# Decoder layer with self-attention, latent-context attention and feed-forward network

A Trainium2 kernel in raw Bass, and a series of changes to it. Each change is traced through the code, then its result is given.

The kernel runs 32 attention units, four head groups for each of four batches in a self-attention layer and then a cross-attention layer, followed by a feed-forward loop over the batches. PE does the projections and scores with operands split into a high and a low `F32R` part, ACT makes most of the high parts and the exponentials, DVE and Pool make the low parts, norms and sums, and SP moves data through `scratch`. The order of work in each unit comes from place numbers sorted when the kernel is built. Counting semaphores such as `g_full`, `g_high` and `g_done` order the engines, and Pool also waits on its own `consts` where its instructions touch the same partitions through different Q7 cores.

## The inputs

The reference program's inputs, by name, type and shape:

~~~text
x: float32 [4, 512, 512]
ctx_512: float32 [4, 1601, 128]
L0_attn_wq: float32 [512, 512]
L0_attn_bq: float32 [512]
L0_attn_wk: float32 [512, 512]
L0_attn_bk: float32 [512]
L0_attn_wv: float32 [512, 512]
L0_attn_bv: float32 [512]
L0_attn_wo: float32 [512, 512]
L0_attn_bo: float32 [512]
L0_xattn_Wq: float32 [512, 512]
L0_xattn_Wkv_expand: float32 [1024, 128]
L0_xattn_Wout: float32 [512, 512]
L0_ffn_proj1: float32 [2048, 512]
L0_ffn_proj1_bias: float32 [2048]
L0_ffn_proj2: float32 [512, 2048]
L0_ffn_proj2_bias: float32 [512]
L0_ffn_gate_w: float32 [512, 8]
~~~

## The kernel

This version passes the check below. Parts that the changes do not touch are left out, as marked.

~~~python
from contextlib import ExitStack
import concourse.bass as bass
from concourse import mybir
F32 = mybir.dt.float32
F32R = mybir.dt.float32r
BF16 = mybir.dt.bfloat16
ALU = mybir.AluOpType
ACT = mybir.ActivationFunctionType
AX = mybir.AxisListType
P = 128
BATCH = 4
SEQ = 512
DIM = 512
HEAD = 32
LATENT = 128
HIDDEN = 2048
KT = DIM // P
GROUPS = 4
HPG = 4
SELF, CROSS = 0, 1
WQ, WK, WV, WO = range(4)
WKV2, WO2, WQ2 = 0, 1, 2
CTX_SLICE = 2
CHUNKS = HIDDEN // P
CHUNK = 2 * DIM
CHUNK_ORDER = [6, 7, 4, 5, 0, 1, 2, 3] + list(range(8, CHUNKS))
STACK = 3 * HEAD
SCALE = float(HEAD) ** -0.5
EPS = 1e-5
MASKED = -1e30
EARLY = 6
FIRST_UPS = 4
CHUNKS_AHEAD = EARLY - FIRST_UPS
SMALL = 5
DMA = 16
UNITS = 2 * BATCH * GROUPS
FIRST_CROSS = BATCH * GROUPS
LAST = 2 * BATCH - 1
STACKED = 4 * DMA
STORED = 2 * DMA
def layer_of(u):
    return CROSS if u >= FIRST_CROSS else SELF
def queries(u, k):
    return k * P if layer_of(u) == CROSS else 0
def keys(u, q):
    return (q + 1) * P if layer_of(u) == CROSS else SEQ
T_FILLS = {SELF: [(k, h, 1) for k in range(KT) for h in range(HPG)],
           CROSS: [(k, h, heads) for k, heads in ((0, 1), (1, 1), (2, 2), (3, 4)) for h in range(0, HPG, heads)]}
S_FILLS = {SELF: [(q, h, 1) for h in range(HPG) for q in range(KT)],
           CROSS: [(q, h, heads) for q, heads in ((0, 4), (1, 2), (2, 1), (3, 1)) for h in range(0, HPG, heads)]}
def fills_before(u):
    cross = max(u - FIRST_CROSS, 0)
    return (u - cross) * len(T_FILLS[SELF]) + cross * len(T_FILLS[CROSS])
def fills_until(u, k, h):
    return fills_before(u) + 1 + [k == a and first <= h < first + heads
                                  for a, first, heads in T_FILLS[layer_of(u)]].index(True)
ADD_HEADS = {SELF: 1, CROSS: 2}
def adds_before(u):
    cross = max(u - FIRST_CROSS, 0)
    return (u - cross) * 2 * HPG + cross * (HPG + HPG // ADD_HEADS[CROSS])
def adds_until(u, k, h):
    return adds_before(u) + (h + 1 if k == 1 else HPG + h // ADD_HEADS[layer_of(u)] + 1)
GENERAL = [6, 7]
FIRST_PIECES, AFTER_TURN = (0.5, 16.8), 3
T_BANKS = [2, 3]
TAIL = 1
FIRST_RAW = 12
CONSTS = 13
CHUNK_PLACES = [(25, (10.0, 12.0)), (26, (10.0, 12.0)), (28, (7.0, 10.0)), (28, (16.0, 20.0)), (29, (10.0, 12.0)),
                (30, (10.0, 12.0))]
PLACES = {
    SELF: dict(body=(31.0, 17.5, 17.5, 28.5), scores=((0.0, 0.6), (2.6, 0.7), (5.8, 0.9), (9.6, 0.8)),
               values=((6.1, 6.2, 10.3, 14.0), (6.1, 6.2, 10.2, 13.7), (6.1, 6.2, 10.2, 13.7), (6.1, 6.2, 13.9, 14.0)),
               max_first=4.4, q=(0.2, 5.3), k=(4.4, 9.0), rest=8.4, stats=0.5, output=5.2),
    CROSS: dict(body=(22.5, 11.5, 11.5, 14.5), scores=((0.0, 0.6), (2.4, 0.6), (5.6, 0.9), (9.0, 0.6)),
                values=((4.6, 5.7, 9.8, 12.3), (4.6, 5.7, 9.8, 12.3), (4.6, 5.7, 9.8, 12.3), (4.6, 5.7, 12.2, 12.3)),
                max_first=4.2, q=(0.2, 4.2), k=(4.2, 6.0), rest=7.7, stats=0.5, output=3.6),
}
def spread(items, first, last):
    step = (last - first) / max(len(items), 1)
    return [(first + (i + 0.5) * step, item) for i, item in enumerate(items)]
def first_order():
    pieces = [(what, which, k) for what, which in (("K", 1), ("V", 2), ("V", 3), ("Q", 2), ("K", 2)) for k in range(KT)]
    work = spread(pieces[:-AFTER_TURN], *FIRST_PIECES) + [(19.0, item) for item in pieces[-AFTER_TURN:]]
    work = [(place, *item) for place, item in work] + [(17.0, "turn", 0, 0)]
    work += [(float(j), "max", j, 0) for j in range(len(S_FILLS[SELF]))]
    return sorted(work, key=lambda item: item[0])
# ... lines 88 to 133 left out
def pieces_of(what, which):
    cross = which >= BATCH if what == "V" else layer_of(which) == CROSS
    return 1 if cross and what != "Q" else KT
def use_of(u, what, which, piece):
    b = u // GROUPS
    if what in ("Q", "K"):
        return (what, which), piece == 0, piece == pieces_of(what, which) - 1
    if what == "V":
        return (what, b + 1, which), piece == 0, piece == pieces_of(what, b + 1) - 1
    if what == "Wo":
        return (what, b - 1, which), piece == 0, piece == GROUPS - 1
    if what == "xT":
        return (what, b + 1, which), True, True
    return None, False, False
PROLOGUE = [("xT", 0, t) for t in range(KT)] + [("Q", 0), ("K", 0), ("V", 0, 0), ("V", 0, 1), ("Q", 1)]
EPILOGUE = [("Wo", LAST, t) for t in range(KT)]
PE_ORDER = {u: pe_order(u) for u in range(-1, UNITS)}
def act_order(u):
    places = PLACES[layer_of(u)]
    work = []
    for place, what, which, piece in PE_ORDER[u]:
        _, _, last = use_of(u, what, which, piece)
        if what in ("scores", "turn"):
            work.append((place, what, which))
        elif last and what in ("Q", "K", "xT"):
            work.append((place + 0.2, what, which))
    if u > 0:
        work.append((places["output"], "output", u - 1))
    return sorted(work, key=lambda item: item[0])
def dve_order(u):
    b, g = divmod(u, GROUPS)
    places = PLACES[layer_of(u)]
    work = []
    for place, what, which, piece in PE_ORDER[u]:
        _, _, last = use_of(u, what, which, piece)
        if what == "max":
            work.append((place, what, which))
        elif what == "sums":
            work.append((place + 0.2, "divide", 0))
        elif last:
            work.append((place + (0.9 if what in ("Q", "K", "xT") else 0.3), what, which))
        if what == "xT":
            work.append((place - (2.5 if which < 2 else 1.5), "norm", which))
    if u >= 0 and g == GROUPS - 1 and b < LAST:
        work += [(places["stats"] + t * 0.1, "stats", t) for t in range(KT)] + [(places["stats"] + 0.5, "moments", 0)]
    return sorted(work, key=lambda item: item[0])
ACT_ORDER = {u: act_order(u) for u in range(-1, UNITS)}
DVE_ORDER = {u: dve_order(u) for u in range(-1, UNITS)}
def bank_uses():
    full = PROLOGUE + [use_of(u, *item[1:])[0] for u in range(-1, UNITS) for item in PE_ORDER[u]
                       if use_of(u, *item[1:])[2]] + EPILOGUE
# ... lines 185 to 191 left out
USES, FULL, DONE, HIGHS = bank_uses()
BANK = {name: GENERAL[n % 2] for n, name in enumerate(USES)}
def decoder_layer(nc, x, ctxT, wT, bq, bk, bv, bo, wq2T, wkv2T, wo2T, p1T, b1, p2T, b2, out, scratch):
# ... lines 195 to 197 left out
    with ctx:
        def sem(name):
            return ctx.enter_context(nc.semaphore(name))
        def sb(name, shape, dt, scope=ctx):
            return scope.enter_context(nc.sbuf_tensor(name, shape, dt))
# ... lines 203 to 223 left out
        WH = sb("WH", [P, 4, KT, DIM], F32R, attn)
        stackQ = sb("stackQ", [P, 2, HPG, SEQ], F32R, attn)
        stackK = sb("stackK", [P, 2, HPG, SEQ], F32R, attn)
        WL = sb("WL", [P, 4, KT, DIM], F32R, attn)
        PT = sb("PT", [P, 8, SEQ], F32, attn)
# ... lines 229 to 231 left out
        V = sb("V", [P, KT, DIM], F32, attn)
# ... lines 233 to 235 left out
        FH = sb("FH", [P, CHUNKS, CHUNK], F32R, ffn)
        FL = sb("FL", [P, CHUNKS, CHUNK], F32R, ffn)
# ... lines 238 to 245 left out
        bv_b, bo_b = raw[:, 0:DIM], raw[:, DIM:CHUNK]
        stH, stL = (stage[:, 0, :], stage[:, 2, :]), (stage[:, 1, :], stage[:, 3, :])
        PS = ctx.enter_context(nc.psum_tensor("PS", [P, 8, 512], F32))
        S_BANK, T_BANK, O_BANK, R_BANK, G_BANK = 0, 2, 4, 5, 6
        ACC_BANK, H_BANK = 0, 4
        x_loaded = [sem("x_loaded0"), sem("x_loaded1")]
        x_rest_loaded = [sem(f"x_rest_loaded{b}") for b in range(1, BATCH)]
        stored = [sem("q_stored"), sem("k_stored")]
        small_loaded = sem("small_loaded")
        w_loaded = [sem(f"w_loaded{m}") for m in range(4)]
        consts = sem("consts")
        wH_ready = sem("wH_ready")
        w_ready = sem("w_ready")
# ... lines 259 to 301 left out
        out_stored = sem("out_stored")
        def G(name):
            return PS[:, BANK[name], :]
        def xn(b, t):
            if not isinstance(b, int) or b > 2 * BATCH:
                return xnf[:, t % 2, :]
            return P_sum[:, t, :] if b == 0 else PT[:, t % 2, :]
        def F(t):
            return PS[:, G_BANK + t % 2, :]
        def residual(row):
            return x_res[:, bass.ds(row, 1), :].rearrange("p o n -> p (o n)")
        def row_of(b):
            return b % BATCH * KT
        def H(b, i):
            first = isinstance(b, int) and b == 0 and i < FIRST_UPS
            return PS[:, ACC_BANK + i if first else H_BANK + i % 2, :]
        def fraw(i):
            return (raw, raw2)[i % 2][:, :]
        def ctx_slice(j):
            return CTX_SLICE + j % 2
        def half(n):
            return raw[:, n % 2 * DIM:n % 2 * DIM + DIM]
        def chunk_sources(j):
            return [(KT, p1T.rearrange("(k p) n -> p k n", p=P)[:, :, j * P:(j + 1) * P]), (None, p2T[j * P:(j + 1) * P, :])]
        def pieces(buf, split):
            return buf.rearrange("p (k n) -> p k n", k=split) if split else buf
        Q_LAST, K_LAST = ("Q", FIRST_CROSS - 1), ("K", FIRST_CROSS - 1)
        RAW = []
        def weight(unit, place, src, m, k, last):
            RAW.append((unit, place, None, src, WH[:, m, k, :], WL[:, m, k, :], last))
        for k in range(KT):
            weight(FIRST_RAW, (0.7, 2.0, 8.0, 8.8)[k], wq2T[k * P:(k + 1) * P, :], WQ2, k, ("V", BATCH - 1, KT - 1))
        for k in range(2):
            weight(FIRST_RAW, (19.0, 20.5)[k], wkv2T[:, k * DIM:(k + 1) * DIM], WKV2, k, Q_LAST)
        CTX = {0: len(RAW)}
        weight(FIRST_RAW, 28.0, ctxT[0, :, 0:SEQ], WKV2, ctx_slice(0), Q_LAST)
        for k in range(KT):
            weight(FIRST_RAW + max(k, 1), (10.0, 14.0, 14.0, 14.0)[k], wo2T[k * P:(k + 1) * P, :], WO2, k, K_LAST)
        for j in range(1, BATCH):
            CTX[j] = len(RAW)
            weight(FIRST_CROSS + 4 * (j - 1), 10.0, ctxT[j, :, 0:SEQ], WKV2, ctx_slice(j),
                   Q_LAST if j < 2 else ("K", FIRST_CROSS + 4 * (j - 2) + 3))
        FIRST_CHUNK = len(RAW)
# ... lines 345 to 347 left out
                unit, places = CHUNK_PLACES[i]
                cols = slice(h * DIM, (h + 1) * DIM)
                RAW.append((unit, places[h], split, src, FH[:, j, cols], FL[:, j, cols],
                            (("Wo", BATCH - 1, KT - 1), ("Q", UNITS - 1), ("K", UNITS - 1))[i // 2]))
        RAW_TOTAL = len(RAW)
        assert RAW == sorted(RAW, key=lambda entry: entry[:2])
        def raws_of(u, first=0.0, last=99.0):
            return [n for n in range(RAW_TOTAL) if RAW[n][0] == u and first <= RAW[n][1] < last]
        block = ctx.enter_context(nc.Block())
        @block.sync
        def _(sp):
            for t in (0, 2):
                sp.dma_start(x_res[:, t:t + 2, :], x_t[0, :, t:t + 2, :]).then_inc(x_loaded[t // 2], DMA)
            for m, buf in ((WQ, PT[:, 0:4, :]), (WK, PT[:, 4:8, :]), (WV, V[:, :, :])):
                sp.dma_start(buf, wT[m].rearrange("(k p) n -> p k n", p=P)).then_inc(w_loaded[m], DMA)
            sp.wait_ge(wqo_ready, KT)
            sp.dma_start(PT[:, 0:4, :], wT[WO].rearrange("(k p) n -> p k n", p=P)).then_inc(w_loaded[WO], DMA)
            def store_parts(u, is_k):
                sp.wait_ge(g_done, DONE["QK"[is_k], u] + 1)
                for part in range(2):
                    sp.dma_start(scratch[int(is_k), u % 2, part],
                                 stage[:, 2 * is_k + part, :].bitcast(F32)).then_inc(stored[int(is_k)], DMA)
            def load_stacks(u):
                par = u % 2
                if u >= 2:
                    sp.wait_ge(t_full, fills_before(u - 1))
                for is_k, stack in ((0, stackQ), (1, stackK)):
                    sp.wait_ge(stored[is_k], (u + 1) * STORED)
                    pair, single = (HEAD, 0) if is_k else (0, 2 * HEAD)
                    sp.dma_start(stack[pair:pair + 2 * HEAD, par, :, :].bitcast(F32),
                                 scratch[is_k, par].rearrange("s r h n -> (s r) h n")).then_inc(stack_in[par], DMA)
                    sp.dma_start(stack[single:single + HEAD, par, :, :].bitcast(F32),
                                 scratch[is_k, par, 0]).then_inc(stack_in[par], DMA)
            for u in range(2):
                store_parts(u, False)
                store_parts(u, True)
                load_stacks(u)
                for b in (1,) if u == 0 else range(2, BATCH):
                    sp.dma_start(x_res[:, b * KT:(b + 1) * KT, :], x_t[b]).then_inc(x_rest_loaded[b - 1], DMA)
            store_parts(2, False)
            store_parts(2, True)
            for u in range(UNITS):
                if u + 2 < UNITS:
                    load_stacks(u + 2)
                if u + 3 < UNITS:
                    store_parts(u + 3, False)
                    store_parts(u + 3, True)
            sp.wait_ge(g_full, FULL["Wo", LAST, KT - 1] + 1)
            sp.dma_start(b2_b[:, :], b2).then_inc(b2_loaded, DMA)
            for i in range(EARLY, CHUNKS):
                if i == EARLY + 1:
                    sp.wait_ge(raw_split, RAW_TOTAL)
                elif i > EARLY + 1:
                    sp.wait_ge(fw_ready, i - 1 - EARLY)
                for h, (split, src) in enumerate(chunk_sources(CHUNK_ORDER[i])):
                    sp.dma_start(pieces(fraw(i)[:, h * DIM:(h + 1) * DIM], split), src).then_inc(fw_loaded[i % 2], DMA)
            with sp.Fori(0, BATCH - 1) as b:
                sp.wait_ge(y_done, b * KT + KT)
                sp.dma_start(out_t[bass.ds(b, 1)].rearrange("o p t n -> (o p) t n"),
                             x_res[:, bass.ds(b * KT, KT), :]).then_inc(out_stored, DMA)
            for t in range(KT):
                row = (BATCH - 1) * KT + t
                sp.wait_ge(y_done, row + 1)
                sp.dma_start(out_t[BATCH - 1, :, t, :], x_res[:, row, :]).then_inc(out_stored, DMA)
            sp.wait_ge(out_stored, DMA * (BATCH - 1 + KT))
        @block.gpsimd
        def _(pool):
            pool.memset(ident[:, :], 0.0).then_inc(ident_ready, 1)
            pool.wait_ge(ident_ready, 1)
            pool.affine_select(out=ident[:, :], in_=ident[:, :], compare_op=ALU.not_equal, fill=1.0,
                               base=0, pattern=[[-1, P]], channel_multiplier=1).then_inc(ident_ready, 1)
            pool.memset(mhalf[:, :], -0.5).then_inc(consts, 1)
            pool.memset(epsc[:, :], EPS).then_inc(consts, 1)
            pool.memset(ones[:, :], 1.0).then_inc(consts, 1)
            pool.memset(identb[:, :], 0.0).then_inc(consts, 1)
            pool.memset(mask_qk[:, :], 0.0).then_inc(consts, 1)
            pool.memset(mask_kq[:, :], 0.0).then_inc(consts, 1)
            pool.wait_ge(consts, 6)
            pool.affine_select(out=identb[:, :], in_=identb[:, :], compare_op=ALU.not_equal, fill=1.0,
                               base=0, pattern=[[-1, P]], channel_multiplier=1).then_inc(consts, 1)
            pool.affine_select(out=mask_qk[:, :], in_=mask_qk[:, :], compare_op=ALU.is_ge, fill=MASKED,
                               base=0, pattern=[[-1, P]], channel_multiplier=1).then_inc(consts, 1)
            pool.affine_select(out=mask_kq[:, :], in_=mask_kq[:, :], compare_op=ALU.is_ge, fill=MASKED,
                               base=0, pattern=[[1, P]], channel_multiplier=-1).then_inc(consts, 1)
            def later_consts():
                pool.memset(m_cols[:, :, :], 0.0).then_inc(consts, 1)
                pool.wait_ge(consts, CONSTS - 3)
                pool.memset(stackK[STACK:STACK + HPG, :, :, :].bitcast(F32), 0.0).then_inc(consts, 1)
                for par in range(2):
                    rows = stackK[STACK:STACK + HPG, par, :, :]
                    pool.wait_ge(consts, CONSTS - 2 + par)
                    pool.affine_select(out=rows, in_=rows.bitcast(F32), compare_op=ALU.not_equal, fill=-1.0,
                                       base=0, pattern=[[-1, HPG], [0, SEQ]], channel_multiplier=1).then_inc(consts, 1)
                pool.wait_ge(consts, CONSTS)
            def low_weight(m, buf, k):
                pool.wait_ge(wH_ready, m * KT + k + 1)
                pool.tensor_tensor(WL[:, m, k, :], buf[:, k, :], WH[:, m, k, :].bitcast(F32),
                                   ALU.subtract).then_inc(wqo_ready, 1)
            def root(b):
                pool.wait_ge(mv_done, b * KT + KT)
                pool.tensor_tensor(veps[:, :], mv[:, :, 1], epsc[:, :], ALU.add).then_inc(veps_done, 1)
                pool.wait_ge(veps_done, b + 1)
                pool.tensor_tensor(rstd[:, :], veps[:, :], mhalf[:, :], ALU.pow).then_inc(rstd_done, 1)
            def add_bo(b, t):
                pool.wait_ge(xn_done, b * KT + (t + 1))
                tile = residual(b * KT + t)
                pool.tensor_tensor(tile, tile, bo_b, ALU.add).then_inc(bo_added, 1)
            def load_raw(n):
                if n >= 2:
                    pool.wait_ge(raw_split, n - 1)
                _, _, split, src, _, _, _ = RAW[n]
                pool.dma_start(pieces(half(n), split), src).then_inc(raw_loaded[n % 2], DMA)
            def low_raw(n):
                _, _, _, _, high, low, _ = RAW[n]
                pool.wait_ge(raw_high, n + 1)
                pool.tensor_tensor(low, half(n), high.bitcast(F32), ALU.subtract).then_inc(raw_split, 1)
                if n + 2 < RAW_TOTAL:
                    load_raw(n + 2)
            def low_output(u):
                pool.wait_ge(oH_done, u + 1)
                pool.tensor_tensor(oTL[:, u % GROUPS, :], oT[:, :], oTH[:, u % GROUPS, :].bitcast(F32),
                                   ALU.subtract).then_inc(oL_done, 1)
            def add_probabilities(u, k, h):
                heads = ADD_HEADS[layer_of(u)] if k == 2 else 1
                pool.wait_ge(p_ready, fills_until(u, k, h + heads - 1))
                if k == 1:
                    if h == HPG - 1 and u:
                        pool.wait_ge(oL_done, u)
                    pool.tensor_tensor(P_sum[:, h, :], PT[:, h, :], PT[:, 4 + h, :], ALU.add).then_inc(p_added, 1)
                else:
                    if h == 0:
                        pool.wait_ge(p_added, adds_until(u, 1, HPG - 1))
                    q0 = queries(u, k)
                    sums = P_sum[:, h:h + heads, q0:SEQ]
                    pool.tensor_tensor(sums, sums, PT[:, h:h + heads, q0:SEQ], ALU.add).then_inc(p_added, 1)
            root(0)
            for k in range(KT):
                low_weight(WQ, PT[:, 0:4, :], k)
            later_consts()
            for k in range(KT):
                low_weight(WO, PT[:, 0:4, :], k)
            pool.wait_ge(small_loaded, DMA * SMALL)
            for t in range(KT):
                add_bo(0, t)
            for u in range(UNITS):
                b, g = divmod(u, GROUPS)
                if u == FIRST_CROSS:
                    pool.wait_ge(p_used, FIRST_CROSS * KT)
                    pool.memset(PT[:, 4:8, 0:P], 0.0).then_inc(zeroed, 1)
                    pool.wait_ge(zeroed, 1)
                for n in raws_of(u, 0.0, 3.0):
                    low_raw(n)
                for h in range(HPG):
                    if u and h == 2:
                        low_output(u - 1)
                    add_probabilities(u, 1, h)
                for n in raws_of(u, 3.0, 9.0):
                    low_raw(n)
                for h in range(0, HPG, ADD_HEADS[layer_of(u)]):
                    add_probabilities(u, 2, h)
                for n in raws_of(u, 9.0, 99.0):
                    low_raw(n)
                if u == FIRST_RAW - 1:
                    pool.wait_ge(g_done, DONE["V", BATCH - 1, KT - 1] + 1)
                    pool.wait_ge(bo_added, BATCH * KT)
                    load_raw(0)
                    load_raw(1)
# ... lines 515 to 522 left out
            def ffn_norm(b):
                root(b + 2 * BATCH)
                for t in range(KT):
                    pool.wait_ge(xn_done, b * KT + (2 * BATCH * KT + t + 1))
                    tile = residual(b * KT + t)
                    pool.tensor_tensor(tile, tile, b2_b[:, :], ALU.add).then_inc(b2_added, 1)
            pool.wait_ge(b2_loaded, DMA)
            for t in range(KT):
                pool.wait_ge(xn_done, 2 * BATCH * KT + t + 1)
                pool.tensor_tensor(x_res[:, t, :], x_res[:, t, :], b2_b[:, :], ALU.add).then_inc(b2_added, 1)
            with pool.Fori(1, BATCH) as b:
                ffn_norm(b)
        @block.scalar
        def _(act):
            for dst, src in ((bqc[:, :], bq), (bkc[:, :], bk), (bv_b, bv), (bo_b, bo), (b1c[:, :], b1)):
                act.dma_start(dst, src).then_inc(small_loaded, DMA)
            def high_weight(m, buf):
                act.wait_ge(w_loaded[m], DMA)
                for k in range(KT):
                    nc.scalar.activation(WH[:, m, k, :], buf[:, k, :], ACT.Copy).then_inc(wH_ready, 1)
            def high_xT(b, t):
                name = "xT", b, t
                act.wait_ge(g_full, FULL[name] + 1)
                nc.scalar.activation(xTH[:, :, t * P:(t + 1) * P],
                                     G(name).rearrange("p (k n) -> p k n", k=KT), ACT.Copy).then_inc(g_high, 1)
            def high_QK(u, is_k):
                name = "QK"[is_k], u
                act.wait_ge(g_full, FULL[name] + 1)
                if u:
                    act.wait_ge(stored[int(is_k)], u * STORED)
                if layer_of(u) == SELF:
                    bias = (bkc if is_k else bqc)[:, u % GROUPS:u % GROUPS + 1]
                    nc.scalar.activation(stH[is_k], G(name), ACT.Identity, bias=bias).then_inc(g_high, 1)
                else:
                    nc.scalar.activation(stH[is_k], G(name), ACT.Copy).then_inc(g_high, 1)
            def high_output(u):
                b, g = divmod(u, GROUPS)
                act.wait_ge(o_done, u + 1)
                if g == 0 and b:
                    act.wait_ge(g_full, FULL["Wo", b - 1, KT - 1] + 1)
                nc.scalar.activation(oTH[:, g, :], oT[:, :], ACT.Copy).then_inc(oH_done, 1)
            def high_raw(n):
                _, _, _, _, high, _, last = RAW[n]
                act.wait_ge(g_full, FULL[last] + 1)
                act.wait_ge(raw_loaded[n % 2], DMA * (n // 2 + 1))
                nc.scalar.activation(high, half(n), ACT.Copy).then_inc(raw_high, 1)
            def copy_max(u):
                act.wait_ge(m_full, u + 1)
                rows = PS[STACK:STACK + HPG, S_BANK, :].unsqueeze(1).broadcast_to([HPG, 2, SEQ])
                for h in (0, 2):
                    nc.scalar.activation(stackQ[STACK:STACK + HPG, u % 2, h:h + 2, :], rows, ACT.Copy).then_inc(m_copied, 1)
# ... lines 574 to 582 left out
                act.wait_ge(t_full, n + 1)
                q0, slot = queries(u, k), (4 * k + h) % 8
                width = SEQ - q0
                nc.scalar.activation(PT[:, slot:slot + heads, q0:SEQ],
                                     PS[:, T_BANK + n % 2, 0:heads * width].rearrange("p (h n) -> p h n", h=heads),
                                     ACT.Exp, scale=SCALE).then_inc(p_ready, 1)
            high_xT(0, 0)
            high_xT(0, 1)
            high_weight(WQ, PT[:, 0:4, :])
            high_xT(0, 2)
            high_xT(0, 3)
            high_weight(WK, PT[:, 4:8, :])
            act.wait_ge(small_loaded, DMA * SMALL)
            high_QK(0, False)
            high_weight(WV, V)
            high_QK(0, True)
            high_weight(WO, PT[:, 0:4, :])
            high_QK(1, False)
            for u in range(-1, UNITS):
                b = u // GROUPS
                if u == 0:
                    act.wait_ge(wqo_ready, 2 * KT)
                raws = [(RAW[n][1], "raw", n) for n in raws_of(u)]
                for _, what, which in sorted(ACT_ORDER[u] + raws, key=lambda item: item[0]):
# ... lines 607 to 618 left out
            def high_fT(b, t):
                act.wait_ge(f_full, b * KT + (t - (KT - 1)))
                nc.scalar.activation(xTH[:, :, t * P:(t + 1) * P],
                                     F(t).rearrange("p (k n) -> p k n", k=KT), ACT.Copy).then_inc(f_high, 1)
# ... lines 623 to 629 left out
            def high_chunk(i):
                act.wait_ge(fw_loaded[i % 2], DMA * 2 * ((i - EARLY) // 2 + 1))
                nc.scalar.activation(FH[:, CHUNK_ORDER[i], :], fraw(i), ACT.Copy).then_inc(fwH_ready, 1)
            for i in range(CHUNKS):
# ... lines 634 to 650 left out
        def _(pe):
            def product(dst, wH, wL, mH, mL, first, last):
                nc.tensor.matmul(dst, wH, mH, start=first, stop=False)
                nc.tensor.matmul(dst, wH, mL, start=False, stop=False)
                return nc.tensor.matmul(dst, wL, mH, start=False, stop=last)
            def take_bank(name):
                n = FULL[name]
                if n >= 2:
                    pe.wait_ge(g_done, DONE[USES[n - 2]] + 1)
            def transpose_x(b, t):
                name = "xT", b, t
                take_bank(name)
                pe.wait_ge(xn_done, b * KT + (t + 1))
                for k in range(KT):
                    mm = nc.tensor.transpose(G(name)[:, k * P:(k + 1) * P], xn(b, t)[:, k * P:(k + 1) * P], ident[:, :])
                mm.then_inc(g_full, 1)
            def project_QK(u, is_k, pieces=range(KT)):
                name = "QK"[is_k], u
                b, g = divmod(u, GROUPS)
                cross = layer_of(u) == CROSS
                small = cross and is_k
                m = WQ2 if cross else WK if is_k else WQ
                cols = slice(g * P, (g + 1) * P)
                if 0 in pieces:
                    take_bank(name)
                    if g == 0:
                        pe.wait_ge(g_done, DONE["xT", b, KT - 1] + 1)
                        if small:
                            pe.wait_ge(raw_split, CTX[b - BATCH] + 1)
                        elif u == FIRST_CROSS:
                            pe.wait_ge(raw_split, KT)
                if small:
                    at = ctx_slice(b - BATCH)
                    product(G(name), WH[:, WKV2, 0, cols], WL[:, WKV2, 0, cols],
                            WH[:, WKV2, at, :], WL[:, WKV2, at, :], True, True).then_inc(g_full, 1)
                    return
                for k in pieces:
                    mm = product(G(name), WH[:, m, k, cols], WL[:, m, k, cols], xTH[:, k, :], xTL[:, k, :],
                                 k == 0, k == KT - 1)
                if KT - 1 in pieces:
                    mm.then_inc(g_full, 1)
# ... lines 692 to 762 left out
            def transpose_max(u):
                pe.wait_ge(s_done, fills_before(u + 1))
                for q in range(KT):
                    mm = nc.tensor.transpose(PS[0:STACK + HPG, S_BANK, q * P:(q + 1) * P], m_cols[:, q, :], ident[:, :])
                mm.then_inc(m_full, 1)
            def four_heads(dst, q0, lhs, rhs, first, last):
                for h in range(HPG):
                    mm = nc.tensor.matmul(PS[h * HEAD:(h + 1) * HEAD, dst, q0:SEQ], lhs(h), rhs(h),
                                          start=first, stop=last)
                return mm
# ... lines 773 to 784 left out
            def sum_rows(u):
# ... lines 786 to 788 left out
                four_heads(R_BANK, q0, lambda h: ones[:, :], lambda h: PT[:, 4 + h, q0:SEQ],
                           False, True).then_inc(p_used, 1)
            def transpose_f(b, t):
                if isinstance(b, int) and b == 1 and t < 2:
# ... lines 793 to 830 left out
                    mm = product(PS[:, ACC_BANK + t, :], hidH[:, i % 2, rows], hidL[:, i % 2, rows],
                                 FH[:, j, DIM:CHUNK], FL[:, j, DIM:CHUNK], i == 0, i == CHUNKS - 1)
                mm.then_inc(h_used, 1)
            pe.wait_ge(ident_ready, 2)
            for t in range(KT):
                transpose_x(0, t)
            for k in range(KT):
                pe.wait_ge(wqo_ready, k + 1)
                project_QK(0, False, (k,))
            pe.wait_ge(w_ready, KT)
            project_QK(0, True)
            pe.wait_ge(w_ready, 2 * KT)
            project_V(0, 0)
            project_V(0, 1)
            project_QK(1, False)
            pe.wait_ge(consts, CONSTS)
            for u in range(-1, UNITS):
                b = u // GROUPS
                for _, what, which, piece in PE_ORDER[u]:
# ... lines 850 to 867 left out
                    else:
                        up(0, which, (piece,))
            def ffn_batch(b, first, last):
                for i in range(FIRST_UPS if first else 0, CHUNKS):
                    up(b, i)
# ... lines 873 to 892 left out
        def _(dve):
            def low_weight(m, buf, k):
                dve.wait_ge(wH_ready, m * KT + k + 1)
                nc.vector.tensor_tensor(WL[:, m, k, :], buf[:, k, :], WH[:, m, k, :].bitcast(F32),
                                        ALU.subtract).then_inc(w_ready, 1)
            def norm_stats(t, first_row):
                nc.vector.bn_stats(stats[:, t, :], residual(first_row + t)).then_inc(stats_done, 1)
            def norm_aggregate(b):
                dve.wait_ge(stats_done, b * KT + KT)
                nc.vector.memset(spare[:, :], 0.0).then_inc(spare_done, 1)
                for t in range(KT):
                    nc.vector.bn_aggr(mv[:, t, :], stats[:, t, :]).then_inc(mv_done, 1)
            def norm_moments(b, first_row):
                for t in range(KT):
                    norm_stats(t, first_row)
                norm_aggregate(b)
            def first_moments():
                for t in range(KT):
                    if t % 2 == 0:
                        dve.wait_ge(x_loaded[t // 2], DMA)
                    norm_stats(t, 0)
                norm_aggregate(0)
            def normed(b, t, first_row):
                if t == 0:
                    dve.wait_ge(rstd_done, b + 1)
                if isinstance(b, int) and 0 < b <= 2 * BATCH and t >= 2:
                    dve.wait_ge(g_full, FULL["xT", b, t - 2] + 1)
                if isinstance(b, int) and 0 < b <= 2 * BATCH and t == 0:
                    u = (b - 1) * GROUPS
                    dve.wait_ge(p_used, KT * u + 3)
                    dve.wait_ge(p_added, adds_until(u, 2, 1))
                nc.vector.tensor_scalar(xn(b, t), residual(first_row + t), mv[:, t, 0:1], rstd[:, t:t + 1],
                                        ALU.subtract, ALU.mult).then_inc(xn_done, 1)
            def low_xT(b, t):
                name = "xT", b, t
                dve.wait_ge(g_high, HIGHS[name])
                nc.vector.tensor_tensor(xTL[:, :, t * P:(t + 1) * P], G(name).rearrange("p (k n) -> p k n", k=KT),
                                        xTH[:, :, t * P:(t + 1) * P].bitcast(F32), ALU.subtract).then_inc(g_done, 1)
            def low_QK(u, is_k):
                name = "QK"[is_k], u
                dve.wait_ge(g_high, HIGHS[name])
                if layer_of(u) == SELF:
                    bias = (bkc if is_k else bqc)[:, u % GROUPS:u % GROUPS + 1]
                    nc.vector.scalar_tensor_tensor(out=stL[is_k], in0=G(name), scalar=bias, in1=stH[is_k].bitcast(F32),
                                                   op0=ALU.add, op1=ALU.subtract).then_inc(g_done, 1)
                else:
                    nc.vector.tensor_tensor(stL[is_k], G(name), stH[is_k].bitcast(F32), ALU.subtract).then_inc(g_done, 1)
            def take_V(b, t):
                name = "V", b, t
                dve.wait_ge(g_full, FULL[name] + 1)
                if b < BATCH:
                    nc.vector.tensor_tensor(V[:, t, :], G(name), bv_b, ALU.add).then_inc(g_done, 1)
                else:
                    nc.vector.tensor_copy(V[:, t, :], G(name)).then_inc(g_done, 1)
            def add_residual(b, t):
                name = "Wo", b, t
                dve.wait_ge(g_full, FULL[name] + 1)
                if b < BATCH:
                    dve.wait_ge(bo_added, b * KT + (t + 1))
                tile = residual(row_of(b) + t)
                nc.vector.tensor_tensor(tile, tile, G(name), ALU.add).then_inc(g_done, 1)
            def maximum(u, i):
                q, h, heads = S_FILLS[layer_of(u)][i]
                m = fills_before(u) + i
                n = keys(u, q)
                dve.wait_ge(s_full, m + 1)
                nc.vector.tensor_reduce(m_cols[:, q, STACK + h:STACK + h + heads],
                                        PS[:, S_BANK + m % 2, 0:heads * n].rearrange("p (h n) -> p h n", h=heads),
                                        AX.X, ALU.max).then_inc(s_done, 1)
            def divide(u):
                dve.wait_ge(p_used, KT * (u + 1))
                if u:
                    dve.wait_ge(oL_done, u)
                nc.vector.reciprocal(oT[:, :], PS[:, R_BANK, :]).then_inc(r_done, 1)
                dve.wait_ge(r_done, u + 1)
                nc.vector.tensor_tensor(oT[:, :], PS[:, O_BANK, :], oT[:, :], ALU.mult).then_inc(o_done, 1)
            def in_unit(u):
                b = u // GROUPS
                for _, what, which in DVE_ORDER[u]:
                    if what == "max":
                        maximum(u + 1, which)
                    elif what == "divide":
                        divide(u)
                    elif what == "norm":
                        normed(b + 1, which, row_of(b + 1))
                    elif what == "stats":
                        if b + 2 < BATCH:
                            dve.wait_ge(x_rest_loaded[b + 1], DMA)
                        norm_stats(which, row_of(b + 2))
                    elif what == "moments":
                        norm_aggregate(b + 2)
                    elif what == "xT":
                        low_xT(b + 1, which)
                    elif what == "V":
                        take_V(b + 1, which)
                    elif what == "Wo":
                        add_residual(b - 1, which)
                    else:
                        low_QK(which, what == "K")
            first_moments()
            for t in range(KT):
                normed(0, t, 0)
            for t in range(KT):
                low_xT(0, t)
            for k in range(KT):
                low_weight(WK, PT[:, 4:8, :], k)
            dve.wait_ge(small_loaded, DMA * SMALL)
            low_QK(0, False)
            for k in range(KT):
                low_weight(WV, V, k)
            low_QK(0, True)
            take_V(0, 0)
            take_V(0, 1)
            low_QK(1, False)
            in_unit(-1)
            for u in range(UNITS):
                if u == 0:
                    dve.wait_ge(x_rest_loaded[0], DMA)
                    norm_moments(1, row_of(1))
                in_unit(u)
            def low_chunk(i):
                dve.wait_ge(fwH_ready, i + 1 - EARLY)
                j = CHUNK_ORDER[i]
                nc.vector.tensor_tensor(FL[:, j, :], fraw(i), FH[:, j, :].bitcast(F32),
                                        ALU.subtract).then_inc(fw_ready, 1)
            def low_fT(b, t):
                dve.wait_ge(f_high, b * KT + (t + 1 - KT))
                nc.vector.tensor_tensor(xTL[:, :, t * P:(t + 1) * P], F(t).rearrange("p (k n) -> p k n", k=KT),
                                        xTH[:, :, t * P:(t + 1) * P].bitcast(F32), ALU.subtract).then_inc(f_done, 1)
            def split_hidden(b, i):
                dve.wait_ge(h_gelu, b * CHUNKS + (i + 1))
                if not (isinstance(b, int) and b == 0 and i < 2):
                    dve.wait_ge(h_used, b * CHUNKS + (i - 1))
                nc.vector.tensor_copy(hidH[:, i % 2, :], hid[:, i % 2, :]).then_inc(h_high, 1)
                dve.wait_ge(h_high, b * CHUNKS + (i + 1))
                nc.vector.tensor_tensor(hidL[:, i % 2, :], hid[:, i % 2, :], hidH[:, i % 2, :].bitcast(F32),
                                        ALU.subtract).then_inc(h_ready, 1)
            def norm_first(b):
                for t in (0, 1):
                    normed(b + 2 * BATCH, t, b * KT)
            def norm_transposed(b):
                for t in range(KT):
                    low_fT(b, t)
                    if t < 2:
                        normed(b + 2 * BATCH, t + 2, b * KT)
            def take_out(b):
                dve.wait_ge(h_used, b * CHUNKS + CHUNKS)
                for t in range(KT):
                    dve.wait_ge(b2_added, b * KT + (t + 1))
                    tile = residual(b * KT + t)
                    nc.vector.tensor_tensor(tile, tile, PS[:, ACC_BANK + t, :], ALU.add).then_inc(y_done, 1)
            def ffn_batch(b, first, last):
                for i in range(CHUNKS):
                    if first and i == 2:
# ... lines 1047 to 1062 left out
_WEIGHTS = ("L0_attn_wq", "L0_attn_wk", "L0_attn_wv", "L0_attn_wo")
def kernel(**inputs):
# ... lines 1065 to 1067 left out
    def rows(name):
        return np.ascontiguousarray(np.broadcast_to(np.asarray(inputs[name]), (P, DIM)))
    def columns(name):
        return np.ascontiguousarray(np.asarray(inputs[name]).reshape(-1, P).T)
    def turned(name):
        return np.ascontiguousarray(np.swapaxes(np.asarray(inputs[name]), -1, -2))
    heads = np.arange(DIM).reshape(GROUPS, HPG, HEAD).transpose(0, 2, 1).reshape(-1)
    def interleaved(a):
        a = np.array(a)
        a[..., :DIM] = a[..., heads]
        return a
# ... lines 1079 to 1096 left out
    args = [nc.dram_tensor(n, a.shape, mybir.dt.from_np(a.dtype), kind="ExternalInput").ap() for n, a in arrays.items()]
    out = nc.dram_tensor("out", (BATCH, SEQ, DIM), F32, kind="ExternalOutput").ap()
    scratch = nc.dram_tensor("scratch", (2, 2, 2, HEAD, HPG, SEQ), F32, kind="Internal").ap()
# ... lines 1100 to 1103 left out
~~~

## The check

Each version is built for the chip and then run in the instruction-level simulator with its race detector on. The run must end, and the outputs must be finite and agree with the reference within bounds. A version can fail by a data race (a PSUM bank conflict among them), a semaphore race, a deadlock, NaN or inf, wrong values, a read of memory that it has not written, or a refusal by the build. The simulator fills memory that was never written with NaN and refuses most reads of bytes that still belong to an earlier tile.

## Change 1, to the kernel above

~~~diff
--- before.py
+++ after.py
@@ -834,9 +834,8 @@
             pe.wait_ge(ident_ready, 2)
             for t in range(KT):
                 transpose_x(0, t)
-            for k in range(KT):
-                pe.wait_ge(wqo_ready, k + 1)
-                project_QK(0, False, (k,))
+            pe.wait_ge(wqo_ready, KT)
+            project_QK(0, False)
             pe.wait_ge(w_ready, KT)
             project_QK(0, True)
             pe.wait_ge(w_ready, 2 * KT)
@@ -976,8 +975,6 @@
                     elif what == "norm":
                         normed(b + 1, which, row_of(b + 1))
                     elif what == "stats":
-                        if b + 2 < BATCH:
-                            dve.wait_ge(x_rest_loaded[b + 1], DMA)
                         norm_stats(which, row_of(b + 2))
                     elif what == "moments":
                         norm_aggregate(b + 2)
~~~

On PE, one wait for `wqo_ready` at `KT` followed by a whole `project_QK(0, False)` replaces the per-piece waits, and on DVE the `x_rest_loaded[b + 1]` wait before `norm_stats` is removed. Two things are to be checked: whether the loads of batches 2 and 3 into `x_res` are ordered before `norm_stats` reads those rows, and whether `wqo_ready` at `KT` covers every `WL` slice that `project_QK(0, False)` reads.

SP issues the loads of batches 2 and 3 after `load_stacks(1)` and before `store_parts(2, False)`. DVE reads batch 2 in `in_unit(3)` and batch 3 in `in_unit(7)`. `in_unit(2)` already runs `maximum(u + 1, which)` for unit 3, whose Q was stored only after `low_QK(3, False)`. That call follows `high_QK(3, False)`, which waits for `stored[0]` at 3 * 32 = 96, every Q store of units 0 to 2. Loads and stores have slowest dimensions of 128 or 32, so each uses 16 engines. The Trainium skill's "DMA: Bandwidth & Descriptors" says an engine's semaphore write lands only after all its earlier writes. The x rows have therefore landed.

Pool's `low_weight(WQ, ...)` raises `wqo_ready` once for each `k`, four in all, each after `wH_ready` at `k + 1`. The `WO` slices raise it later, since SP loads their input only after `sp.wait_ge(wqo_ready, KT)`. A count of 4 thus means all four `WH` and `WL` slices. `project_QK(0, False)` reads exactly k = 0 to 3, takes its bank once and raises `g_full` once.

Verdict: it passes the check.

Result: the version passed the check.

## Change 2, to the kernel above

This one passes the check and is taken as given; a later change starts from it.

~~~diff
--- before.py
+++ after.py
@@ -175,7 +175,7 @@
         if what == "xT":
             work.append((place - (2.5 if which < 2 else 1.5), "norm", which))
     if u >= 0 and g == GROUPS - 1 and b < LAST:
-        work += [(places["stats"] + t * 0.1, "stats", t) for t in range(KT)] + [(places["stats"] + 0.5, "moments", 0)]
+        work += [(6.0 + t, "stats", t) for t in range(KT)] + [(6.0 + KT, "moments", 0)]
     return sorted(work, key=lambda item: item[0])
 ACT_ORDER = {u: act_order(u) for u in range(-1, UNITS)}
 DVE_ORDER = {u: dve_order(u) for u in range(-1, UNITS)}
~~~

## Change 3, on top of change 2

This one passes the check and is taken as given; later changes start from it.

~~~diff
--- before.py
+++ after.py
@@ -71,10 +71,10 @@
 PLACES = {
     SELF: dict(body=(31.0, 17.5, 17.5, 28.5), scores=((0.0, 0.6), (2.6, 0.7), (5.8, 0.9), (9.6, 0.8)),
                values=((6.1, 6.2, 10.3, 14.0), (6.1, 6.2, 10.2, 13.7), (6.1, 6.2, 10.2, 13.7), (6.1, 6.2, 13.9, 14.0)),
-               max_first=4.4, q=(0.2, 5.3), k=(4.4, 9.0), rest=8.4, stats=0.5, output=5.2),
+               max_first=4.4, q=(0.2, 5.3), k=(4.4, 9.0), rest=8.4, output=5.2),
     CROSS: dict(body=(22.5, 11.5, 11.5, 14.5), scores=((0.0, 0.6), (2.4, 0.6), (5.6, 0.9), (9.0, 0.6)),
                 values=((4.6, 5.7, 9.8, 12.3), (4.6, 5.7, 9.8, 12.3), (4.6, 5.7, 9.8, 12.3), (4.6, 5.7, 12.2, 12.3)),
-                max_first=4.2, q=(0.2, 4.2), k=(4.2, 6.0), rest=7.7, stats=0.5, output=3.6),
+                max_first=4.2, q=(0.2, 4.2), k=(4.2, 6.0), rest=7.7, output=3.6),
 }
 def spread(items, first, last):
     step = (last - first) / max(len(items), 1)
@@ -162,7 +162,6 @@
     return sorted(work, key=lambda item: item[0])
 def dve_order(u):
     b, g = divmod(u, GROUPS)
-    places = PLACES[layer_of(u)]
     work = []
     for place, what, which, piece in PE_ORDER[u]:
         _, _, last = use_of(u, what, which, piece)
@@ -330,11 +329,11 @@
         def weight(unit, place, src, m, k, last):
             RAW.append((unit, place, None, src, WH[:, m, k, :], WL[:, m, k, :], last))
         for k in range(KT):
-            weight(FIRST_RAW, (0.7, 2.0, 8.0, 8.8)[k], wq2T[k * P:(k + 1) * P, :], WQ2, k, ("V", BATCH - 1, KT - 1))
+            weight(FIRST_RAW, (0.7, 2.0, 12.0, 14.0)[k], wq2T[k * P:(k + 1) * P, :], WQ2, k, ("V", BATCH - 1, KT - 1))
         for k in range(2):
-            weight(FIRST_RAW, (19.0, 20.5)[k], wkv2T[:, k * DIM:(k + 1) * DIM], WKV2, k, Q_LAST)
+            weight(FIRST_RAW, (20.0, 22.5)[k], wkv2T[:, k * DIM:(k + 1) * DIM], WKV2, k, Q_LAST)
         CTX = {0: len(RAW)}
-        weight(FIRST_RAW, 28.0, ctxT[0, :, 0:SEQ], WKV2, ctx_slice(0), Q_LAST)
+        weight(FIRST_RAW, 29.0, ctxT[0, :, 0:SEQ], WKV2, ctx_slice(0), Q_LAST)
         for k in range(KT):
             weight(FIRST_RAW + max(k, 1), (10.0, 14.0, 14.0, 14.0)[k], wo2T[k * P:(k + 1) * P, :], WO2, k, K_LAST)
         for j in range(1, BATCH):
@@ -351,8 +350,8 @@
                             (("Wo", BATCH - 1, KT - 1), ("Q", UNITS - 1), ("K", UNITS - 1))[i // 2]))
         RAW_TOTAL = len(RAW)
         assert RAW == sorted(RAW, key=lambda entry: entry[:2])
-        def raws_of(u, first=0.0, last=99.0):
-            return [n for n in range(RAW_TOTAL) if RAW[n][0] == u and first <= RAW[n][1] < last]
+        def raws_of(u):
+            return [n for n in range(RAW_TOTAL) if RAW[n][0] == u]
         block = ctx.enter_context(nc.Block())
         @block.sync
         def _(sp):
@@ -495,17 +494,16 @@
                     pool.wait_ge(p_used, FIRST_CROSS * KT)
                     pool.memset(PT[:, 4:8, 0:P], 0.0).then_inc(zeroed, 1)
                     pool.wait_ge(zeroed, 1)
-                for n in raws_of(u, 0.0, 3.0):
-                    low_raw(n)
+                if u == FIRST_RAW:
+                    for n in raws_of(u)[:2]:
+                        low_raw(n)
                 for h in range(HPG):
                     if u and h == 2:
                         low_output(u - 1)
                     add_probabilities(u, 1, h)
-                for n in raws_of(u, 3.0, 9.0):
-                    low_raw(n)
                 for h in range(0, HPG, ADD_HEADS[layer_of(u)]):
                     add_probabilities(u, 2, h)
-                for n in raws_of(u, 9.0, 99.0):
+                for n in raws_of(u)[2 if u == FIRST_RAW else 0:]:
                     low_raw(n)
                 if u == FIRST_RAW - 1:
                     pool.wait_ge(g_done, DONE["V", BATCH - 1, KT - 1] + 1)
~~~

## Change 4, on top of change 3

~~~diff
--- before.py
+++ after.py
@@ -248,7 +248,7 @@
         S_BANK, T_BANK, O_BANK, R_BANK, G_BANK = 0, 2, 4, 5, 6
         ACC_BANK, H_BANK = 0, 4
         x_loaded = [sem("x_loaded0"), sem("x_loaded1")]
-        x_rest_loaded = [sem(f"x_rest_loaded{b}") for b in range(1, BATCH)]
+        x_rest_loaded = sem("x_rest_loaded")
         stored = [sem("q_stored"), sem("k_stored")]
         small_loaded = sem("small_loaded")
         w_loaded = [sem(f"w_loaded{m}") for m in range(4)]
@@ -304,7 +304,7 @@
         def xn(b, t):
             if not isinstance(b, int) or b > 2 * BATCH:
                 return xnf[:, t % 2, :]
-            return P_sum[:, t, :] if b == 0 else PT[:, t % 2, :]
+            return P_sum[:, t % 2, :] if b == 0 else PT[:, t % 2, :]
         def F(t):
             return PS[:, G_BANK + t % 2, :]
         def residual(row):
@@ -361,6 +361,8 @@
                 sp.dma_start(buf, wT[m].rearrange("(k p) n -> p k n", p=P)).then_inc(w_loaded[m], DMA)
             sp.wait_ge(wqo_ready, KT)
             sp.dma_start(PT[:, 0:4, :], wT[WO].rearrange("(k p) n -> p k n", p=P)).then_inc(w_loaded[WO], DMA)
+            sp.dma_start(x_res[:, KT:BATCH * KT, :].rearrange("p (b t) n -> p b t n", b=BATCH - 1),
+                         x.rearrange("b (t p) n -> p b t n", p=P)[:, 1:BATCH]).then_inc(x_rest_loaded, DMA)
             def store_parts(u, is_k):
                 sp.wait_ge(g_done, DONE["QK"[is_k], u] + 1)
                 for part in range(2):
@@ -381,8 +383,6 @@
                 store_parts(u, False)
                 store_parts(u, True)
                 load_stacks(u)
-                for b in (1,) if u == 0 else range(2, BATCH):
-                    sp.dma_start(x_res[:, b * KT:(b + 1) * KT, :], x_t[b]).then_inc(x_rest_loaded[b - 1], DMA)
             store_parts(2, False)
             store_parts(2, True)
             for u in range(UNITS):
@@ -430,7 +430,6 @@
                                base=0, pattern=[[1, P]], channel_multiplier=-1).then_inc(consts, 1)
             def later_consts():
                 pool.memset(m_cols[:, :, :], 0.0).then_inc(consts, 1)
-                pool.wait_ge(consts, CONSTS - 3)
                 pool.memset(stackK[STACK:STACK + HPG, :, :, :].bitcast(F32), 0.0).then_inc(consts, 1)
                 for par in range(2):
                     rows = stackK[STACK:STACK + HPG, par, :, :]
@@ -832,9 +831,8 @@
             pe.wait_ge(ident_ready, 2)
             for t in range(KT):
                 transpose_x(0, t)
-            for k in range(KT):
-                pe.wait_ge(wqo_ready, k + 1)
-                project_QK(0, False, (k,))
+            pe.wait_ge(wqo_ready, KT)
+            project_QK(0, False)
             pe.wait_ge(w_ready, KT)
             project_QK(0, True)
             pe.wait_ge(w_ready, 2 * KT)
@@ -974,8 +972,6 @@
                     elif what == "norm":
                         normed(b + 1, which, row_of(b + 1))
                     elif what == "stats":
-                        if b + 2 < BATCH:
-                            dve.wait_ge(x_rest_loaded[b + 1], DMA)
                         norm_stats(which, row_of(b + 2))
                     elif what == "moments":
                         norm_aggregate(b + 2)
@@ -988,10 +984,14 @@
                     else:
                         low_QK(which, what == "K")
             first_moments()
-            for t in range(KT):
-                normed(0, t, 0)
-            for t in range(KT):
-                low_xT(0, t)
+            normed(0, 0, 0)
+            normed(0, 1, 0)
+            low_xT(0, 0)
+            normed(0, 2, 0)
+            low_xT(0, 1)
+            normed(0, 3, 0)
+            low_xT(0, 2)
+            low_xT(0, 3)
             for k in range(KT):
                 low_weight(WK, PT[:, 4:8, :], k)
             dve.wait_ge(small_loaded, DMA * SMALL)
@@ -1005,7 +1005,7 @@
             in_unit(-1)
             for u in range(UNITS):
                 if u == 0:
-                    dve.wait_ge(x_rest_loaded[0], DMA)
+                    dve.wait_ge(x_rest_loaded, DMA)
                     norm_moments(1, row_of(1))
                 in_unit(u)
             def low_chunk(i):
~~~

`xn` for batch 0 now alternates two `P_sum` slots with `normed` and `low_xT` interleaved, one DMA under a single `x_rest_loaded` loads batches 1 to 3, and some waits are merged or removed. Two things are to be checked: whether PE has transposed a `P_sum` slot before `normed` rewrites it, and whether the one `x_rest_loaded` wait precedes every read of those `x_res` rows.

`normed(0, 2, 0)` rewrites `P_sum` slot 0 behind `low_xT(0, 0)`, which waits for `g_high` from `high_xT(0, 0)`, itself behind the `g_full` of tile 0's last transpose. `low_xT(0, 1)` guards slot 1 before `normed(0, 3, 0)` likewise. Both slots hold.

One DMA raises `x_rest_loaded` by 16. DVE waits for it before `norm_moments(1, row_of(1))`, its first read of rows 4 to 15, and its later reads follow. That place holds too.

The third place is `later_consts`, which loses `pool.wait_ge(consts, CONSTS - 3)`. The `m_cols` memset raises `consts` to 10, and the deleted wait asked for that 10. Now the memset of `stackK[STACK:STACK + HPG, ...]`, partitions 96 to 99, issues directly behind it; the next wait, for 11, comes afterwards. Core 6 writes partitions 96 to 111 of `m_cols`, while the four-partition memset need not fall to core 6: the deleted wait separated two memsets that share no bytes. By the Trainium skill's "GPSIMD Engine Reference", a core starts the next instruction once its own share is done. Another core can therefore write those partitions while core 6 still does, a race although the buffers share no bytes.

Verdict: it fails with a data race.

Result: the version failed with a data race.

~~~text
RaceCondition: Serialization hazard (Pool instruction with Q7 core 6 writing SBUF partitions 96-111 then Pool instruction with Q7 core 0 writing SBUF partitions 96-111): the earlier instruction is Pool instruction #23 and engine Pool is only synchronized with Pool instructions through #18 when the current instruction issues; two Q7 cores both reading, or both writing, the same 16 SBUF partitions at the same time can corrupt data and hang the Pool engine (seen on trn2 hardware). Make the Pool engine wait for the earlier instruction's completion before it issues the current one.
Earlier instruction:
I-572 :  PL Memset out=[dt.float32@m_cols_set:[[400, 128], [1, 400]]] mode=Const constant=0  update:S[consts]++1
Current instruction:
[cut]
~~~

## Change 5, on top of change 3

~~~diff
--- before.py
+++ after.py
@@ -248,7 +248,7 @@
         S_BANK, T_BANK, O_BANK, R_BANK, G_BANK = 0, 2, 4, 5, 6
         ACC_BANK, H_BANK = 0, 4
         x_loaded = [sem("x_loaded0"), sem("x_loaded1")]
-        x_rest_loaded = [sem(f"x_rest_loaded{b}") for b in range(1, BATCH)]
+        x_rest_loaded = sem("x_rest_loaded")
         stored = [sem("q_stored"), sem("k_stored")]
         small_loaded = sem("small_loaded")
         w_loaded = [sem(f"w_loaded{m}") for m in range(4)]
@@ -304,7 +304,7 @@
         def xn(b, t):
             if not isinstance(b, int) or b > 2 * BATCH:
                 return xnf[:, t % 2, :]
-            return P_sum[:, t, :] if b == 0 else PT[:, t % 2, :]
+            return P_sum[:, t % 2, :] if b == 0 else PT[:, t % 2, :]
         def F(t):
             return PS[:, G_BANK + t % 2, :]
         def residual(row):
@@ -361,6 +361,8 @@
                 sp.dma_start(buf, wT[m].rearrange("(k p) n -> p k n", p=P)).then_inc(w_loaded[m], DMA)
             sp.wait_ge(wqo_ready, KT)
             sp.dma_start(PT[:, 0:4, :], wT[WO].rearrange("(k p) n -> p k n", p=P)).then_inc(w_loaded[WO], DMA)
+            sp.dma_start(x_res[:, KT:BATCH * KT, :].rearrange("p (b t) n -> p b t n", b=BATCH - 1),
+                         x.rearrange("b (t p) n -> p b t n", p=P)[:, 1:BATCH]).then_inc(x_rest_loaded, DMA)
             def store_parts(u, is_k):
                 sp.wait_ge(g_done, DONE["QK"[is_k], u] + 1)
                 for part in range(2):
@@ -381,8 +383,6 @@
                 store_parts(u, False)
                 store_parts(u, True)
                 load_stacks(u)
-                for b in (1,) if u == 0 else range(2, BATCH):
-                    sp.dma_start(x_res[:, b * KT:(b + 1) * KT, :], x_t[b]).then_inc(x_rest_loaded[b - 1], DMA)
             store_parts(2, False)
             store_parts(2, True)
             for u in range(UNITS):
@@ -430,14 +430,12 @@
                                base=0, pattern=[[1, P]], channel_multiplier=-1).then_inc(consts, 1)
             def later_consts():
                 pool.memset(m_cols[:, :, :], 0.0).then_inc(consts, 1)
-                pool.wait_ge(consts, CONSTS - 3)
                 pool.memset(stackK[STACK:STACK + HPG, :, :, :].bitcast(F32), 0.0).then_inc(consts, 1)
                 for par in range(2):
                     rows = stackK[STACK:STACK + HPG, par, :, :]
                     pool.wait_ge(consts, CONSTS - 2 + par)
                     pool.affine_select(out=rows, in_=rows.bitcast(F32), compare_op=ALU.not_equal, fill=-1.0,
                                        base=0, pattern=[[-1, HPG], [0, SEQ]], channel_multiplier=1).then_inc(consts, 1)
-                pool.wait_ge(consts, CONSTS)
             def low_weight(m, buf, k):
                 pool.wait_ge(wH_ready, m * KT + k + 1)
                 pool.tensor_tensor(WL[:, m, k, :], buf[:, k, :], WH[:, m, k, :].bitcast(F32),
@@ -584,11 +582,9 @@
                 nc.scalar.activation(PT[:, slot:slot + heads, q0:SEQ],
                                      PS[:, T_BANK + n % 2, 0:heads * width].rearrange("p (h n) -> p h n", h=heads),
                                      ACT.Exp, scale=SCALE).then_inc(p_ready, 1)
-            high_xT(0, 0)
-            high_xT(0, 1)
             high_weight(WQ, PT[:, 0:4, :])
-            high_xT(0, 2)
-            high_xT(0, 3)
+            for t in range(KT):
+                high_xT(0, t)
             high_weight(WK, PT[:, 4:8, :])
             act.wait_ge(small_loaded, DMA * SMALL)
             high_QK(0, False)
@@ -832,9 +828,8 @@
             pe.wait_ge(ident_ready, 2)
             for t in range(KT):
                 transpose_x(0, t)
-            for k in range(KT):
-                pe.wait_ge(wqo_ready, k + 1)
-                project_QK(0, False, (k,))
+            pe.wait_ge(wqo_ready, KT)
+            project_QK(0, False)
             pe.wait_ge(w_ready, KT)
             project_QK(0, True)
             pe.wait_ge(w_ready, 2 * KT)
@@ -974,8 +969,6 @@
                     elif what == "norm":
                         normed(b + 1, which, row_of(b + 1))
                     elif what == "stats":
-                        if b + 2 < BATCH:
-                            dve.wait_ge(x_rest_loaded[b + 1], DMA)
                         norm_stats(which, row_of(b + 2))
                     elif what == "moments":
                         norm_aggregate(b + 2)
@@ -988,10 +981,14 @@
                     else:
                         low_QK(which, what == "K")
             first_moments()
-            for t in range(KT):
-                normed(0, t, 0)
-            for t in range(KT):
-                low_xT(0, t)
+            normed(0, 0, 0)
+            normed(0, 1, 0)
+            low_xT(0, 0)
+            normed(0, 2, 0)
+            low_xT(0, 1)
+            normed(0, 3, 0)
+            low_xT(0, 2)
+            low_xT(0, 3)
             for k in range(KT):
                 low_weight(WK, PT[:, 4:8, :], k)
             dve.wait_ge(small_loaded, DMA * SMALL)
@@ -1005,7 +1002,7 @@
             in_unit(-1)
             for u in range(UNITS):
                 if u == 0:
-                    dve.wait_ge(x_rest_loaded[0], DMA)
+                    dve.wait_ge(x_rest_loaded, DMA)
                     norm_moments(1, row_of(1))
                 in_unit(u)
             def low_chunk(i):
~~~

Batch 0 uses two `P_sum` slots, one DMA loads the remaining `x_res` rows, ACT runs `high_weight(WQ, ...)` before all `high_xT` calls, and several waits, two on `consts` included, are merged or removed. Two things are to be checked: whether `normed` rewrites a `P_sum` slot only after its transpose, without a cycle of waits, and whether the remaining `x_rest_loaded` wait covers every later `x_res` read.

`normed(0, 2, 0)` and `normed(0, 3, 0)` stand behind `low_xT(0, 0)` and `low_xT(0, 1)`. Each follows `high_xT`, which waits for its tile's transposes in `g_full`, so both `P_sum` slots are read before reuse. `high_weight(WQ, ...)` ahead of `high_xT` needs only `w_loaded[WQ]`, whose DMA SP issues without a wait, so no circle forms.

The single `x_rest_loaded` wait, for 16, precedes `norm_moments(1, row_of(1))`, DVE's first read of rows 4 to 15. This holds.

The break is in `later_consts`. The `m_cols` memset covers 128 partitions and brings `consts` to 10. With the wait for `CONSTS - 3` = 10 gone, the `stackK` memset on partitions 96 to 99 issues at once. Another Q7 core than core 6 can serve it as soon as its own rows of `m_cols` are finished, while core 6 may still be writing partitions 96 to 111. Two cores write within the same 16 partitions, a data race.

The deleted wait for `CONSTS` is a second fault, leaving the last select unordered against `low_weight(WO, ...)`. It comes later in Pool's order, so the memsets are met first.

Verdict: it fails with a data race.

Result: the version failed with a data race.

~~~text
RaceCondition: Serialization hazard (Pool instruction with Q7 core 6 writing SBUF partitions 96-111 then Pool instruction with Q7 core 0 writing SBUF partitions 96-111): the earlier instruction is Pool instruction #23 and engine Pool is only synchronized with Pool instructions through #17 when the current instruction issues; two Q7 cores both reading, or both writing, the same 16 SBUF partitions at the same time can corrupt data and hang the Pool engine (seen on trn2 hardware). Make the Pool engine wait for the earlier instruction's completion before it issues the current one.
Earlier instruction:
I-572 :  PL Memset out=[dt.float32@m_cols_set:[[400, 128], [1, 400]]] mode=Const constant=0  update:S[consts]++1
Current instruction:
[cut]
~~~
